# A change to a kernel

A Trainium2 kernel in raw Bass. Each change is traced through the code before it is run; then its result is given, and at the end why.

## The inputs

From the reference program:

~~~python
kernel_name = 'mk_adaln_d1_jaxref_r8_41a9a2'
_drawn_inputs = setup_inputs
def setup_inputs(seed: int=0):
    np.random.seed(seed)
    _w = jnp.asarray
    def _L0_attn_setup():
        import jax, jax.numpy as jnp
        import numpy as np
        NUM_HEADS = 16
        key = jax.random.key(seed)
        k1, k2, k3 = jax.random.split(key, 3)
        B, S, H = (2, 256, 256)
        x = jax.random.normal(k1, (B, S, H), dtype=jnp.float32)
        lim_qkv = (6.0 / (H + 3 * H)) ** 0.5
        lim_out = (6.0 / (H + H)) ** 0.5
        Wqkv = jax.random.uniform(k2, (3 * H, H), jnp.float32, -lim_qkv, lim_qkv)
        bqkv = jnp.zeros((3 * H,), jnp.float32)
        Wout = jax.random.uniform(k3, (H, H), jnp.float32, -lim_out, lim_out)
        bout = jnp.zeros((H,), jnp.float32)
        return {'x': x, 'Wqkv': Wqkv, 'bqkv': bqkv, 'Wout': Wout, 'bout': bout}
    _L0_attn_in = _L0_attn_setup()
    def _L0_ffn_setup():
        import jax, jax.numpy as jnp
        import numpy as np
        E, H, I = (8, 256, 512)
        TOP_K = 1
        B, S = (1, 256)
        key = jax.random.key(seed)
        ks = jax.random.split(key, 7)
        std = 0.02
        return {'hidden_states': jax.random.normal(ks[0], (B, S, H), dtype=jnp.float32), 'router_w': jax.random.normal(ks[1], (E, H), dtype=jnp.float32) * std, 'gate_up_proj': jax.random.normal(ks[2], (E, H, 2 * I), dtype=jnp.float32) * std, 'down_proj': jax.random.normal(ks[3], (E, I, H), dtype=jnp.float32) * std, 'shared_gate_w': jax.random.normal(ks[4], (H, I), dtype=jnp.float32) * std, 'shared_up_w': jax.random.normal(ks[5], (H, I), dtype=jnp.float32) * std, 'shared_down_w': jax.random.normal(ks[6], (I, H), dtype=jnp.float32) * std}
    _L0_ffn_in = _L0_ffn_setup()
    _L0_c = _w((lambda *s: np.random.randn(*s).astype(np.float32) * 0.05)(4, 256))
    _L0_wmod = _w((lambda *s: np.random.randn(*s).astype(np.float32) * 0.05)(256, 6 * 256) * 256 ** (-0.5))
    _d = {'L0_attn_x': _L0_attn_in['x'], 'L0_attn_Wqkv': _L0_attn_in['Wqkv'], 'L0_attn_bqkv': _L0_attn_in['bqkv'], 'L0_attn_Wout': _L0_attn_in['Wout'], 'L0_attn_bout': _L0_attn_in['bout'], 'L0_ffn_router_w': _L0_ffn_in['router_w'], 'L0_ffn_gate_up_proj': _L0_ffn_in['gate_up_proj'], 'L0_ffn_down_proj': _L0_ffn_in['down_proj'], 'L0_ffn_shared_gate_w': _L0_ffn_in['shared_gate_w'], 'L0_ffn_shared_up_w': _L0_ffn_in['shared_up_w'], 'L0_ffn_shared_down_w': _L0_ffn_in['shared_down_w'], 'L0_c': _L0_c, 'L0_wmod': _L0_wmod}
    _x0 = _d['L0_attn_x']
    _d['L0_attn_x'] = jax.random.normal(jax.random.fold_in(jax.random.key(seed), 1), (4, 512, 256), dtype=_x0.dtype)
    del _x0
    return _d
def setup_inputs(seed=0):
    import zlib
    import numpy as np
    out = dict(_drawn_inputs(seed))
    spreads = {'L0_attn_bqkv': (0.0, 0.309), 'L0_attn_bout': (0.0, 0.332)}
    factors = {'L0_ffn_router_w': 8.0,
     'L0_ffn_gate_up_proj': 8.0,
     'L0_ffn_down_proj': 8.0,
     'L0_ffn_shared_gate_w': 8.0,
     'L0_ffn_shared_up_w': 8.0,
     'L0_ffn_shared_down_w': 8.0}
    for name, (base, spread) in spreads.items():
        noise = np.random.default_rng([zlib.crc32(name.encode()), seed]).standard_normal(out[name].shape)
        drawn = base * np.exp(spread * noise) if base else spread * noise
        out[name] = jnp.asarray(drawn.astype(out[name].dtype))
    for name, factor in factors.items():
        out[name] = (out[name] * factor).astype(out[name].dtype)
    return out
~~~

## The kernel

This version passes the check below. Parts that the changes do not touch are left out, as marked.

~~~python
import numpy as np
import concourse.bass as bass
from concourse import mybir
from contextlib import ExitStack
F32, F16, BF16, I32 = mybir.dt.float32, mybir.dt.float16, mybir.dt.bfloat16, mybir.dt.int32
U32 = mybir.dt.uint32
ALU = mybir.AluOpType
ACT = mybir.ActivationFunctionType
AX = mybir.AxisListType
P = 128
B, S, H = 4, 512, 256
NH, HD = 16, 16
E, I = 8, 512
TT = S // P
NT = B * TT
KC = H // P
FC = I // P
RT = NT + E - 1
WS = 64.0
EPS = 1e-5
WE = KC * 2 * I + FC * H
WX = 2 * WE
OOB = 1 << 20
NEG = -1e30
UNITS = 11
BU = 4 * UNITS
CUM = [4, 8, 10, 11]
STEP = 1024
RG = 8
# ... lines 30 to 38 stand in the diff
def place(e):
    return (E - e) * WX + (GAP if E - e >= NEAR else 0)
# ... lines 41 to 44 left out
SIDE = [(1, "max", 0, 1), (4, "v", 1, 0), (5, "stats1", 2, 0), (6, "v", 1, 1),
        (9, "attn", -1, 0), (10, "norm1", 2, 0), (11, "attn", -1, 1),
        (14, "turn", 2, 0), (16, "turn", 2, 1), (19, "out", -1, 0), (21, "out", -1, 1),
        (22, "stats2", -1, 0), (23, "qk", 2, 0), (25, "scale2", -1, 0), (25, "qk", 2, 1), (26, "max", 1, 0),
        (27, "scale2", -1, 1), (29, "scale2", -1, 2), (29, "qk", 2, 2),
        (31, "scale2", -1, 3), (31, "qk", 2, 3),
        (20, "bias", 0, 0), (37, "h2", -1, 0), (39, "h2", -1, 1),
        (42, "route", -1, 0), (2, "expo", -2, 0), (4, "score", -2, 0), (6, "rows", -2, 0), (8, "rows", -2, 1)]
# ... lines 53 to 58 stand in the diff
            if at - (min(early, at - 2) if d == 2 else 0) == n and 0 <= b + d < B]
    if b == B - 1:
        jobs += [(job, c, part) for at, job, c, part in LAST if at == n]
    return jobs
def build(nc, x, wqkvT, bqkv, bqkc, woutT, bout, rwT, gup, down, sgw, suw, sdw, cT, wmod, out):
    ctx = ExitStack()
    with ctx:
        def sb(name, shape, dt=F32):
            return ctx.enter_context(nc.sbuf_tensor(name, shape, dt))
        def sem(name):
            return ctx.enter_context(nc.semaphore(name))
# ... lines 70 to 75 stand in the diff
        rowg = sb("rowg", [P, RG, 2 * H])
# ... lines 77 to 82 stand in the diff
        ffn = W[:, NEAR * WX:NEAR * WX + GAP].bitcast(F32)
        probs = W[:, (E + 1) * WX:(E + 1) * WX + GAP].bitcast(F32)
# ... lines 85 to 114 left out
        mv2 = sb("mv2", [P, NT, 2])
        ve2 = sb("ve2", [P, NT])
        rs2 = sb("rs2", [P, NT])
# ... lines 118 to 124 left out
        top = sb("top", [P, NT])
# ... lines 126 to 149 left out
        srow = sb("srow", [P, NT])
# ... lines 151 to 164 left out
        for _ in range(2):
# ... lines 166 to 172 left out
        bc = early(2 * 3 * H).rearrange("p (r n) -> p r n", r=2)
# ... lines 174 to 240 left out
        s_pv = sem("s_pv")
# ... lines 242 to 247 left out
        s_o = sem("s_o")
        s_x2 = sem("s_x2")
        s_mv2 = sem("s_mv2")
        s_rstd2 = sem("s_rstd2")
        s_hm = sem("s_hm")
        s_h2 = sem("s_h2")
        s_h2v = sem("s_h2v")
        s_expo = sem("s_expo")
        s_rows = sem("s_rows")
        s_rows3 = sem("s_rows3")
        s_h2w = sem("s_h2w")
# ... lines 259 to 261 left out
        s_htd = sem("s_htd")
        s_r = sem("s_r")
# ... lines 264 to 273 stand in the diff
        s_hid = sem("s_hid")
        s_hh = sem("s_hh")
# ... lines 276 to 284 left out
        s_top = sem("s_top")
        s_sg = sem("s_sg")
# ... lines 287 to 312 left out
        def released(job, c, k):
            return {"down": (s_ye, TT * c + 2 * (k + 1)),
                    "max": (s_neg, 2 * c + k + 1), "v": (s_v, TT * c + 2 * (k + 1)),
                    "attn": (s_atl, KC * c + k + 1), "turn": (s_h32, KC * c + k + 1),
# ... lines 317 to 349 stand in the diff
        @block.sync
        def _(sp):
            sp.dma_start(x_sb[:, 0:TT, :], x[0].rearrange("(t p) n -> p t n", p=P)).then_inc(s_x[0], 16)
# ... lines 353 to 388 left out
            def mod_rows(b):
                r = b % 2
                if b >= 2:
                    sp.wait_ge(s_h2, TT * (b - 1))
                sp.dma_start(bc[:, r, :], mod_d[b, 0:3 * H].partition_broadcast(P)).then_inc(s_bc[r], 16)
# ... lines 394 to 396 left out
            def maxima(b, f):
                r = b % 2
                sp.wait_ge(s_ngw, 16 * (2 * b + f + 1))
# ... lines 400 to 415 stand in the diff
                    sp.dma_start(dst[:, I:2 * I], suw[u * P:(u + 1) * P, :]).then_inc(s, 16)
                elif e == E:
                    sp.dma_start(dst, sdw.rearrange("(f p) n -> p f n", p=P)).then_inc(s, 32)
                elif u < 2:
# ... lines 420 to 437 stand in the diff
                    maxima(b, 1)
                if b == 0:
                    sp.wait_ge(s_gbb, 16)
# ... lines 441 to 449 stand in the diff
                    qk_out(1, 0)
# ... lines 451 to 460 left out
                    mod_rows(b + 1)
# ... lines 462 to 467 stand in the diff
                    mod_rows(0)
                    sp.dma_start(gbb[:, :, :], mod_d[:, 3 * H:4 * H].partition_broadcast(P)).then_inc(s_gbb, 16)
            def result(b):
                sp.wait_ge(s_x3, TT * (b + 1))
                sp.dma_start(out[b].rearrange("(t p) n -> p t n", p=P),
# ... lines 473 to 484 stand in the diff
        def _(po):
            g = nc.gpsimd
            n_po = [0]
            def link(ins):
                n_po[0] += 1
                ins.then_inc(s_po, 1)
                po.wait_ge(s_po, n_po[0])
# ... lines 492 to 557 left out
            def bias_x(b):
                po.wait_ge(s_bc[b % 2], 16 * (b // 2 + 1))
                po.wait_ge(s_xn, TT * (b + 1))
                if b == 0:
                    po.wait_ge(s_bias, 48)
# ... lines 563 to 567 left out
            def mask(G, j):
                po.wait_ge(s_exp, UNITS * G + CUM[j])
                d = PT[j][:, :, 0:P]
# ... lines 571 to 577 stand in the diff
                n = TT * b + t
                po.wait_ge(s_srow, b + 1)
# ... lines 580 to 589 stand in the diff
            for u in range(4):
                qk_low(0, u)
            constants()
            for b in range(-1, B):
                for n in range(BU):
                    if b < 0 and n in (14, 26):
# ... lines 596 to 605 stand in the diff
                        elif job == "turn":
# ... lines 607 to 615 left out
                        elif job == "rows":
                            rows(c, 2 * k)
# ... lines 618 to 630 stand in the diff
                g.indirect_dma_start(rowg[:, r % RG, :], None, h2_d,
                                     bass.IndirectOffsetOnAxis(ap=gidx[:, r:r + 1].bitcast(U32), axis=0)
                                     ).then_inc(s_gr[r % RG], 16)
# ... lines 634 to 644 stand in the diff
            for r in range(RT):
                po.wait_ge(s_rye, r + 1)
                g.indirect_dma_start(out.rearrange("b s n -> (b s) n"),
                                     bass.IndirectOffsetOnAxis(ap=sidx[:, r:r + 1].bitcast(U32), axis=0),
                                     ry[r % YR], None, bounds_check=B * S - 1, oob_is_err=False,
                                     compute_op=ALU.add).then_inc(s_add[r % YR], 16)
                if r + RG < RT:
                    gather(r + RG)
            for k in range(YR):
                po.wait_ge(s_add[k], 16 * sum(r % YR == k for r in range(RT)))
        @block.scalar
        def _(ac):
# ... lines 657 to 665 left out
            def h_parts(b, k):
# ... lines 667 to 672 left out
                for dst, s in ((h1[:, 0, k], s_h1h), (h32[:, k], s_h32)):
                    a.activation(dst, side_bank("turn", b, k)[:, :], ACT.Identity, bias=sac[:, k, b:b + 1],
                                 scale=cac[:, k, b:b + 1]).then_inc(s, 1)
            def qk_parts(b, u):
# ... lines 677 to 684 left out
                for dst, s in ((qk16[:, 2 * isk, u // 2], s_qh), (q32[:, u % 2], s_q32)):
                    a.activation(dst, side_bank("qk", b, u)[:, :], ACT.Identity,
                                 bias=bqk[:, 2 * isk + u // 2:2 * isk + u // 2 + 1],
                                 scale=1.0 / WS if isk else 0.25 / WS).then_inc(s, 1)
# ... lines 689 to 703 left out
            def attn_high(b, k):
                ac.wait_ge(s_at, KC * b + k + 1)
                if b and k == 0:
                    ac.wait_ge(s_o, TT * b)
                a.activation(aT[:, 0, k], side_bank("attn", b, k)[:, :], ACT.Copy).then_inc(s_ath, 1)
            def h2_high(b, k):
                ac.wait_ge(s_ht, 2 * b + k + 1)
                a.activation(h2T[:, 0, k, S * b:S * (b + 1)], side_bank("h2", b, k)[:, :], ACT.Copy).then_inc(s_hta, 1)
            def expo(b):
                ac.wait_ge(s_top, b + 1)
                a.activation(ex[:, TT * b:TT * (b + 1)], top[:, TT * b:TT * (b + 1)], ACT.Exp,
                             scale=-1.0).then_inc(s_expo, 1)
            def rows(b):
                ac.wait_ge(s_h2w, 16 * b)
# ... lines 718 to 739 stand in the diff
                    ac.wait_ge(s_pv, 16 * (B - 1))
                if n >= 2:
                    ac.wait_ge(s_hid, n - 1)
                deep = n < FC * DEEP
                a.activation(g32[:, n % 2], up_banks(n)[0][:, :], ACT.Tanh if deep else ACT.Silu,
                             scale=0.5 / WS if deep else 1.0 / WS).then_inc(s_silu, 1)
            def hidden_high(n):
                ac.wait_ge(s_hid, n + 1)
                if n >= FC and n % FC == 0:
                    ac.wait_ge(s_y, TT * (n // FC))
                a.activation(hT[:, 0, n % FC], hid[:, n % 2], ACT.Copy).then_inc(s_hh, 1)
# ... lines 751 to 759 left out
            for b in range(-1, B):
                for n in range(BU):
                    G = NG * b + n // UNITS
# ... lines 763 to 766 left out
                    for job, c, k in side_jobs(b, n):
# ... lines 768 to 773 left out
                        elif job == "h2":
                            h2_high(c, k)
                        elif job == "expo":
                            expo(c)
                        elif job == "up":
# ... lines 779 to 809 stand in the diff
                    ac.wait_ge(s_ry, r - 1)
                a.activation(rhT[:, r % 2, 0].rearrange("p f n -> p (f n)"), T1[:, :],
                             ACT.Copy).then_inc(s_rhh, 1)
            def rows_in_high(r):
# ... lines 814 to 816 left out
                a.activation(xT[r % 2][:, 0:H], T0[:, 0:H], ACT.Copy).then_inc(s_rxh, 1)
# ... lines 818 to 829 left out
        def _(ve):
            v = nc.vector
            n_dv = [0]
            def link(ins):
                n_dv[0] += 1
                ins.then_inc(s_dv, 1)
                ve.wait_ge(s_dv, n_dv[0])
# ... lines 837 to 853 left out
            def v_out(b, k):
# ... lines 855 to 859 left out
                for t in (2 * k, 2 * k + 1):
                    dst = v1[b % 2][:, NH * 17 * t:NH * 17 * (t + 1)].rearrange("p (h d) -> p h d", d=17)
# ... lines 862 to 899 left out
            def normalise(G):
                b, gr = G // NG, G % NG
# ... lines 902 to 908 left out
                dst = an.rearrange("p t (h two d) -> p two t h d", two=2, d=HD)[:, par, :, hp0:hp0 + 4]
                v.tensor_tensor(dst, src[:, :, :, 0:HD], r.unsqueeze(3).to_broadcast([P, TT, 4, HD]),
                                ALU.mult).then_inc(s_nrm, 1)
            def attn_low(b, k):
                ve.wait_ge(s_ath, KC * b + k + 1)
                if b and k == 0:
                    ve.wait_ge(s_o, TT * b)
                v.tensor_tensor(aT[:, 1, k], side_bank("attn", b, k)[:, :], aT[:, 0, k],
                                ALU.subtract).then_inc(s_atl, 1)
            def residual(b, k):
# ... lines 919 to 930 left out
            def stats2(b):
                ve.wait_ge(s_x2, TT * (b + 1))
                for t in range(TT):
                    i = v.bn_stats(st2[:, TT * b + t], x_sb[:, TT * b + t])
                link(i)
                for t in range(TT):
                    i = v.bn_aggr(mv2[:, TT * b + t], st2[:, TT * b + t])
                i.then_inc(s_mv2, 1)
            def scale2(b, t):
                n = TT * b + t
                ve.wait_ge(s_mv2, b + 1)
# ... lines 942 to 951 stand in the diff
                                h2T[:, 0, k, S * b:S * (b + 1)], ALU.subtract).then_inc(s_htd, 1)
            def logits(b):
                ve.wait_ge(s_r, b + 1)
                v.tensor_scalar(lg[:, TT * b:TT * (b + 1), :],
                                side_bank("route", b, 0)[:, 0:TT * E].rearrange("p (t e) -> p t e", t=TT),
                                1.0 / WS, None, ALU.mult).then_inc(s_lg, 1)
                ve.wait_ge(s_lg, b + 1)
                v.tensor_reduce(top[:, TT * b:TT * (b + 1)], lg[:, TT * b:TT * (b + 1), :], AX.X,
                                ALU.max).then_inc(s_top, 1)
            def score(b):
                ve.wait_ge(s_expo, b + 1)
# ... lines 963 to 973 stand in the diff
                ve.wait_ge(s_u, n + 1)
# ... lines 975 to 977 left out
                scale = 1.0 / WS
                if n < FC * DEEP:
                    scale = 0.5 / WS ** 2
                    link(v.scalar_tensor_tensor(g32[:, n % 2], g32[:, n % 2], 1.0, up_banks(n)[0][:, :],
                                                ALU.add, ALU.mult))
                v.scalar_tensor_tensor(hid[:, n % 2], up_banks(n)[1][:, :], scale, g32[:, n % 2],
                                       ALU.mult, ALU.mult).then_inc(s_hid, 1)
            def hidden_low(n):
                ve.wait_ge(s_hh, n + 1)
                ve.wait_ge(s_hid, n + 1)
                if n >= FC and n % FC == 0:
                    ve.wait_ge(s_y, TT * (n // FC))
                v.tensor_tensor(hT[:, 1, n % FC], hid[:, n % 2], hT[:, 0, n % FC], ALU.subtract).then_inc(s_hl, 1)
# ... lines 991 to 993 left out
            def shared_out(b, half):
# ... lines 995 to 1019 left out
            for b in range(-1, B):
                for n in range(BU):
                    G = NG * b + n // UNITS
# ... lines 1023 to 1028 left out
                    for job, c, k in side_jobs(b, n):
# ... lines 1030 to 1049 left out
                        elif job == "route":
                            logits(c)
                        elif job == "up":
                            hidden(FC * c + k)
                        elif job == "hidden":
# ... lines 1055 to 1063 stand in the diff
                ve.wait_ge(s_top, B)
                ve.wait_ge(s_const, 5)
                link(v.tensor_tensor(oh[:, :, :], lg[:, :, :], top[:, :].unsqueeze(2).to_broadcast([P, NT, E]),
# ... lines 1067 to 1073 left out
            def slots():
# ... lines 1075 to 1080 left out
                link(v.tensor_tensor_scan(ends[:, :], onesE[:, :], ntile[:, :], 0.0, ALU.mult, ALU.add))
                link(v.tensor_tensor(base[:, :], ends[:, :], ntile[:, :], ALU.subtract))
                link(v.tensor_scalar(base[:, :], base[:, :], float(P), None, ALU.mult))
                link(v.tensor_tensor(posf[:, :, :], rank, base[:, :].unsqueeze(1).to_broadcast([P, NT, E]),
# ... lines 1085 to 1090 stand in the diff
                link(v.tensor_tensor(poslo[:, :], posr[:, :], poshi[:, :], ALU.subtract))
                link(v.tensor_tensor(ohh[:, :, :], itp[:, :].unsqueeze(1).to_broadcast([P, NT, RT]),
                                     poshi[:, :].unsqueeze(2).to_broadcast([P, NT, RT]), ALU.is_equal))
                v.tensor_tensor(ohv[:, :, :], ohh[:, :, :], idp[:, :].unsqueeze(2).to_broadcast([P, NT, RT]),
                                ALU.mult).then_inc(s_pos, 1)
# ... lines 1096 to 1099 left out
            def experts():
                link(v.tensor_tensor(tec[:, :, :], it[:, :].unsqueeze(2).to_broadcast([P, RT, E]),
                                     ends[:, :].unsqueeze(1).to_broadcast([P, RT, E]), ALU.is_ge))
                link(v.tensor_reduce(tef[:, :], tec[:, :, :], AX.X, ALU.add))
                link(v.tensor_scalar(teg[:, :], tef[:, :], E - NEAR + 0.5, float(GAP), ALU.is_lt, ALU.mult))
                link(v.tensor_scalar(tef[:, :], tef[:, :], -float(WX), float(E * WX), ALU.mult, ALU.add))
                v.tensor_tensor(te_i[:, :], tef[:, :], teg[:, :], ALU.add).then_inc(s_te, 1)
            def places():
                ve.wait_ge(s_inv, 1)
                inv = T1[:, H:H + RT]
# ... lines 1110 to 1151 stand in the diff
            def routed_low(r):
                ve.wait_ge(s_rhh, r + 1)
                v.tensor_tensor(rhT[:, r % 2, 1].rearrange("p f n -> p (f n)"), T1[:, :],
                                rhT[:, r % 2, 0].rearrange("p f n -> p (f n)"), ALU.subtract).then_inc(s_rhl, 1)
            def routed_out(r):
# ... lines 1157 to 1159 left out
                v.scalar_tensor_tensor(ry[r % YR], [T2, OTb][r % 2][:, 0:H], 1.0 / WS, rowg[:, r % RG, H:2 * H],
                                       ALU.mult, ALU.mult).then_inc(s_rye, 1)
# ... lines 1162 to 1180 left out
        def _(pe):
# ... lines 1182 to 1251 left out
            def scores_t(N):
# ... lines 1253 to 1260 left out
                before = [n for n in range(max(N - 3, 0), N) if t_bank(n) is t_bank(N)]
# ... lines 1262 to 1271 left out
            def values(G, j):
                b, gr = G // NG, G % NG
# ... lines 1274 to 1293 left out
            def attn_turn(b, k):
                pe.wait_ge(s_nrm, NG * (b + 1))
                if b == B - 1:
                    pe.wait_ge(s_exp, BU * B)
                for t in range(TT):
                    q = t_.transpose(side_bank("attn", b, k)[:, P * t:P * (t + 1)],
                                     an[:, t, P * k:P * (k + 1)], ident[:, :])
                q.then_inc(s_at, 1)
            def output(b, half):
                pe.wait_ge(s_atl, KC * (b + 1))
                if b == 0:
                    pe.wait_ge(s_wl, 2)
                for t in (2 * half, 2 * half + 1):
                    sl = slice(P * t, P * (t + 1))
                    split_mm(side_bank("out", b, half)[:, H * (t % 2):H * (t % 2 + 1)],
                             [(aT[:, 0, k, sl], aT[:, 1, k, sl], wo16[:, 0, k], wo16[:, 1, k])
                              for k in range(KC)]).then_inc(s_o, 1)
            def h2_turn(b, k):
# ... lines 1312 to 1319 stand in the diff
                q.then_inc(s_ht, 1)
            def router(b):
                pe.wait_ge(s_htd, KC * (b + 1))
                for t in range(TT):
                    sl = slice(S * b + P * t, S * b + P * (t + 1))
                    q = split_mm(side_bank("route", b, 0)[:, E * t:E * (t + 1)],
                                 [(h2T[:, 0, k, sl], h2T[:, 1, k, sl], rw16[:, 0, k], rw16[:, 1, k])
                                  for k in range(KC)])
                q.then_inc(s_r, 1)
            def we(e, part, k_or_f, lo, n, is_down=False):
                c = place(e) + part * WE + (KC * 2 * I + H * k_or_f if is_down else 2 * I * k_or_f) + lo
                return W[:, c:c + n]
            def shared_up(n):
                b, f = n // FC, n % FC
# ... lines 1334 to 1340 stand in the diff
                else:
                    pe.wait_ge(s_hid, n - 1)
                if n == FC * DEEP + 1:
# ... lines 1344 to 1349 left out
            def shared_down(b, half):
                pe.wait_ge(s_hl, FC * (b + 1))
                if b == DEEP:
                    pe.wait_ge(s_x2, TT * (B - 1) + 2 * (half + 1))
                elif b > DEEP:
                    pe.wait_ge(s_ye, TT * (b - 1) + 2 * (half + 1))
                for t in (2 * half, 2 * half + 1):
                    y = (M1 if b < DEEP else [T2, OTb][half])[:, H * (t % 2):H * (t % 2 + 1)]
                    sl = slice(P * t, P * (t + 1))
                    split_mm(y, [(hT[:, 0, f, sl], hT[:, 1, f, sl], we(E, 0, f, 0, H, True),
                                  we(E, 1, f, 0, H, True)) for f in range(FC)]).then_inc(s_y, 1)
# ... lines 1361 to 1369 left out
            for b in range(-1, B):
                for n in range(BU):
                    G = NG * b + n // UNITS
# ... lines 1373 to 1412 left out
            def ranks():
# ... lines 1414 to 1426 left out
            def inverse():
                pe.wait_ge(s_pos, 1)
                for t in range(NT):
                    if t % 4 == 0:
                        pe.wait_ge(s_ohl, t // 4 + 1)
                    q = t_.matmul(T1[:, H:H + RT], ohl[:, t], ohv[:, t], start=(t == 0), stop=(t == NT - 1))
                q.then_inc(s_inv, 1)
            def rows_turn(r):
                pe.wait_ge(s_gr[r % RG], 16 * (r // RG + 1))
                if r:
                    pe.wait_ge(s_rxe, r)
# ... lines 1438 to 1466 stand in the diff
                    c = 2 * I * k + half
                    pairs.append((xT[r % 2][:, P * k:P * (k + 1)], xT[r % 2][:, H + P * k:H + P * (k + 1)],
                                  W[:, bass.ds(off + c, I)], W[:, bass.ds(off + (c + WE), I)]))
# ... lines 1470 to 1479 left out
            def down_rows(r, off):
# ... lines 1481 to 1486 left out
                for f in range(FC):
                    c = KC * 2 * I + H * f
                    pairs.append((rhT[:, r % 2, 0, f], rhT[:, r % 2, 1, f],
# ... lines 1490 to 1497 stand in the diff
                    hidden_turn(r - 1)
                if r < RT:
                    offs[r] = t_.value_load(te_i[0:1, r:r + 1], min_val=0, max_val=E * WX + GAP)
# ... lines 1501 to 1537 left out
~~~

## The check

Each version is built for the chip and then run in the instruction-level simulator with its race detector on. The run must end, and the outputs must be finite and agree with the reference within bounds. A version can fail by a data race, a semaphore race, a deadlock, NaN or inf, wrong values, a read of memory that it has not written, or a refusal by the build. The simulator fills memory that was never written with NaN and refuses most reads of bytes that still belong to an earlier tile. The race detector takes semaphore waits and drains, with what follows from them, as order. Queue order serves between TensorE's matmuls and transposes, except in the row-tile case below; on another engine it does not order a compute instruction's write after an earlier compute instruction's read, whatever the distance. It also counts as data races, when nothing orders them, two engines on one PSUM bank and 32-partition quadrant, reads included; two matmuls from different row tiles of one tiling mode into one bank and quadrant; and two Pool instructions in which different Q7 cores both read or both write the same 16 partitions, the cores being counted from each operand's start partition. A wait on an engine's compute instruction covers its earlier compute instructions. Most reads of SBUF or PSUM bytes last written under another tensor's name are refused, padding included.

## Change 1, to the kernel above

~~~diff
--- before.py
+++ after.py
@@ -30,9 +30,10 @@
 YR = 4
 NEAR = 3
 GAP = 10240
-SPLIT_AT = 5
 DEEP = 1
-POOL_UNITS = (9, 11, 13, 15, 17, 19, 21, 23, 25)
+DIRECT = 9
+BOUNCED = 3 * (E + 1) - DIRECT
+POOL_LOW = (0, 1, 2, 4, 6, 9, 10, 12, 14, 15, 17)
 NG = 4
 def group_heads(g):
     return g % 2, 4 * (g // 2)
@@ -53,6 +54,11 @@
 LAST = [(3, "up", 0, 0), (7, "hidden", 0, 0), (8, "up", 0, 1), (12, "hidden", 0, 1), (13, "up", 0, 2),
         (17, "hidden", 0, 2), (18, "up", 0, 3), (24, "hidden", 0, 3), (28, "down", 0, 0),
         (31, "down", 0, 1)]
+SPLITS = {-1: {20: 0, 30: 1, 36: 2},
+          0: {2: 3, 7: 4, 12: 5, 17: 6, 21: 7},
+          1: {2: 8, 7: 9, 12: 10, 17: 11, 21: 12},
+          2: {2: 13, 7: 14, 12: 15, 17: 16, 21: 17, 28: 18, 33: 19, 38: 20},
+          3: {5: 21, 8: 22, 14: 23, 17: 24, 23: 25, 27: 26}}
 def side_jobs(b, n):
     early = 6 if b < 0 else 0
     jobs = [(job, b + d, part) for at, job, d, part in SIDE
@@ -70,6 +76,7 @@
         qk_d = nc.dram_tensor("qk_d", [2, 2, NH, 3, HD, S], F16).ap()
         ng_d = nc.dram_tensor("ng_d", [2, 2, 2, 32, P], F16).ap()
         mod_d = nc.dram_tensor("mod_d", [B, 4 * H], F32).ap()
+        w_d = nc.dram_tensor("w_d", [BOUNCED, P, 2, STEP], F16).ap()
         h2_d = nc.dram_tensor("h2_d", [B * S, 2 * H], F32).ap()
         W = sb("W", [P, (E + 1) * WX + GAP], F16)
         x_sb = sb("x_sb", [P, NT, H])
@@ -77,6 +84,8 @@
         o1 = rowg[:, 4:6, :].rearrange("p r (t n) -> p (r t) n", t=2)
         h2f = o1
         h2s = rowg[:, 6:8, :].rearrange("p r (t n) -> p (r t) n", t=2)
+        ob = [rowg[:, 2 * k:2 * k + 2, :].rearrange("p r n -> p (r n)").bitcast(F16).rearrange("p (s n) -> p s n", s=2)
+              for k in range(2)]
         ohl = rowg[:, 0:2, :].rearrange("p r n -> p (r n)").bitcast(F16).rearrange("p (t n) -> p t n", t=NT)
         h2T = sb("h2T", [P, 2, KC, B * S], F16)
         stage = sb("stage", [P, 3, STEP])
@@ -264,10 +273,13 @@
         s_lg = sem("s_lg")
         s_dv = sem("s_dv")
         s_po = sem("s_po")
-        s_eld = [sem(f"s_eld{r}") for r in range(4)]
+        s_eld = [sem(f"s_eld{r}") for r in range(3)]
         s_eh = sem("s_eh")
+        s_es = sem("s_es")
         s_el = sem("s_el")
         s_elp = sem("s_elp")
+        s_bw = [sem(f"s_bw{r}") for r in range(2)]
+        s_wld = sem("s_wld")
         s_g = sem("s_g")
         s_u = sem("s_u")
         s_silu = sem("s_silu")
@@ -317,33 +329,24 @@
                     "out": (s_x2, TT * c + 2 * (k + 1)), "qk": (s_q32, 4 * c + k + 1),
                     "h2": (s_htd, 2 * c + k + 1), "route": (s_lg, c + 1)}[job]
         unit_list = [(E - i, u) for i in (0, 1, 2, 3, 4, 8, 5, 6, 7) for u in range(3)]
-        def split_done(n):
-            by_pool = n in POOL_UNITS
-            return (s_elp if by_pool else s_el,
-                    sum((m in POOL_UNITS) == by_pool for m in range(n + 1)))
-        def slot(n):
-            return n % 3 if n < 12 else (n - 12) % 4
-        def staged(n):
-            if slot(n) < 3:
-                return stage[:, slot(n), :].rearrange("p (s n) -> p s n", s=4)
-            return h2T[:, :, :, 0:S].bitcast(F32).rearrange("p a k n -> p (a k) n")
-        def loaded_count(n):
-            return 32 * sum(slot(m) == slot(n) for m in range(n + 1))
+        def unit(k):
+            return k + DIRECT if k < BOUNCED else k - BOUNCED
+        def low_done(k):
+            by_pool = k in POOL_LOW
+            return (s_elp if by_pool else s_el, sum((m in POOL_LOW) == by_pool for m in range(k + 1)))
+        def staged(k):
+            return stage[:, k % 3, :].rearrange("p (s n) -> p s n", s=4)
         def weights(n, part):
             e, u = unit_list[n]
             c = place(e) + STEP * u + part * WE
             return W[:, c:c + STEP].rearrange("p (s n) -> p s n", s=4)
+        def split_part(k, part):
+            if k < BOUNCED:
+                return ob[k % 2][:, part].rearrange("p (s n) -> p s n", s=4)
+            return weights(unit(k), part)
         def up_banks(n):
             return (S0, S1) if n < FC * DEEP or n % 2 == 0 else (M0, M1)
         NU = len(unit_list)
-        def early_splits(b, gr):
-            if b == B - 2:
-                return range(gr, gr + 1) if gr < 3 else range(0)
-            if b == B - 1:
-                return range(3 + 2 * gr, 5 + 2 * gr) if gr < 3 else range(0)
-            return range(0)
-        def ffn_splits(n):
-            return (2, 2, 1, 2, 1, 1, 2, 2, 1, 2, 1, 1)[n - FC * DEEP]
         gu_v = gup.rearrange("e (k p) n -> e k p n", p=P)
         dn_v = down.rearrange("e (f p) n -> e p f n", p=P)
         block = ctx.enter_context(nc.Block())
@@ -400,16 +403,13 @@
                 src = ng_d[r, f].rearrange("s (two i t) q -> two s i (t q)", two=2, i=4)
                 for par in range(2):
                     sp.dma_start(qs[r][P - 2:P, 4 * f:4 * f + 4, par], src[par]).then_inc(s_ng[r][f], 16)
-            def expert_load(n):
-                e, u = unit_list[n]
-                if n == 0:
+            def stage_load(k):
+                e, u = unit_list[unit(k)]
+                if k == 0:
                     sp.wait_ge(s_mp, 1)
-                before = [m for m in range(n) if slot(m) == slot(n)]
-                if before:
-                    sp.wait_ge(*split_done(before[-1]))
-                elif n >= 12:
-                    sp.wait_ge(s_u, FC)
-                dst, s = staged(n), s_eld[slot(n)]
+                if k >= 3:
+                    sp.wait_ge(*low_done(k - 3))
+                dst, s = staged(k), s_eld[k % 3]
                 if e == E and u < 2:
                     dst = dst.rearrange("p s n -> p (s n)")
                     sp.dma_start(dst[:, 0:I], sgw[u * P:(u + 1) * P, :]).then_inc(s, 16)
@@ -420,18 +420,24 @@
                     sp.dma_start(dst, gu_v[e, u].rearrange("p (s n) -> p s n", s=4)).then_inc(s, 32)
                 else:
                     sp.dma_start(dst, dn_v[e]).then_inc(s, 32)
+            def halves_out(k):
+                sp.wait_ge(*low_done(k))
+                sp.dma_start(w_d[k], ob[k % 2]).then_inc(s_bw[k % 2], 16)
+            def halves_in(k):
+                e, u = unit_list[unit(k)]
+                c = place(e)
+                dst = W[:, c:c + WX].rearrange("p (s n) -> p s n", s=2)[:, :, STEP * u:STEP * (u + 1)]
+                sp.dma_start(dst, w_d[k]).then_inc(s_wld, 16)
             def rows_out(b):
-                if b < B - 1:
-                    sp.wait_ge(s_rows, TT * (b + 1))
-                else:
-                    sp.wait_ge(s_rows3, TT)
+                sp.wait_ge(s_rows, TT * (b + 1))
                 sp.dma_start(h2_d[S * b:S * (b + 1), 0:H].rearrange("(t p) n -> p t n", p=P),
                              h2s).then_inc(s_h2w, 16)
             qk_out(0, 0)
             stacks(0, 0)
             qk_out(0, 1)
             stacks(0, 1)
-            loaded = 0
+            for k in range(3):
+                stage_load(k)
             for b in range(-1, B):
                 if b >= 0:
                     maxima_out(b, 1)
@@ -441,9 +447,13 @@
                     for c in range(B):
                         sp.dma_start(h2_d[S * c:S * (c + 1), H:2 * H].rearrange("(t p) n -> p t n", p=P),
                                      gbb[:, c].unsqueeze(1).to_broadcast([P, TT, H])).then_inc(s_gw, 16)
-                while loaded < {-1: 0, 0: 3, 1: 3, 2: 6, 3: 12}[b]:
-                    expert_load(loaded)
-                    loaded += 1
+                if b == B - 1:
+                    for k in range(BOUNCED + 3, NU):
+                        stage_load(k)
+                elif b >= 0:
+                    for k in range(3 + 5 * b, 8 + 5 * b):
+                        halves_out(k)
+                        stage_load(k + 3)
                 if b >= 2:
                     rows_out(b - 2)
                 if b < 0:
@@ -462,6 +472,9 @@
                 if b + 2 < B:
                     stacks(b + 2, 1)
                 if b < 0:
+                    for k in range(3):
+                        halves_out(k)
+                        stage_load(k + 3)
                     sp.wait_ge(s_m4, 1)
                     sp.dma_start(mod_d[:, :], m4[:, :]).then_inc(s_md, 16)
                     sp.wait_ge(s_md, 16)
@@ -473,12 +486,18 @@
                              x_sb[:, TT * b:TT * (b + 1), :]).then_inc(s_out, 16)
             for b in range(DEEP):
                 result(b)
-            for n in range(loaded, NU):
-                if n == 14:
-                    rows_out(B - 2)
-                if n == 23:
-                    rows_out(B - 1)
-                expert_load(n)
+            for k in range(2):
+                sp.wait_ge(s_bw[k], 8 * BOUNCED)
+            sp.wait_ge(s_pv, 16 * B)
+            for k in range(0, 9):
+                halves_in(k)
+            rows_out(B - 2)
+            sp.wait_ge(s_o, NT)
+            for k in range(9, 12):
+                halves_in(k)
+            sp.wait_ge(s_h2v, TT)
+            for k in range(12, BOUNCED):
+                halves_in(k)
             for b in range(DEEP, B):
                 result(b)
         @block.gpsimd
@@ -571,7 +590,7 @@
                 g.affine_select(out=d, in_=d, compare_op=ALU.is_ge, fill=0.0, base=0,
                                 pattern=[[0, 4], [1, P]], channel_multiplier=-1).then_inc(s_msk, 1)
             def modulate2(b, t):
-                po.wait_ge(s_hm, TT * b + t + 1 - (2 if b == B - 1 else 0))
+                po.wait_ge(s_hm, TT * b + t + 1)
                 link(g.tensor_tensor(h2f[:, t], h2f[:, t], bc[:, b % 2, 2 * H:3 * H], ALU.mult))
                 g.tensor_tensor(h2f[:, t], h2f[:, t], bc[:, b % 2, H:2 * H], ALU.add).then_inc(s_h2, 1)
             def rows(b, t):
@@ -580,10 +599,11 @@
                 if b and t == 0:
                     po.wait_ge(s_h2w, 16 * b)
                 g.tensor_scalar(h2s[:, t], h2f[:, t], srow[:, n:n + 1], 0.0, ALU.mult, ALU.add).then_inc(s_rows, 1)
-            def split_low(n):
-                po.wait_ge(s_eh, n + 1)
-                link(g.tensor_scalar(staged(n), staged(n), WS, 0.0, ALU.mult, ALU.add))
-                g.tensor_tensor(weights(n, 1), staged(n), weights(n, 0), ALU.subtract).then_inc(s_elp, 1)
+            def split_low(k):
+                if k not in POOL_LOW:
+                    return
+                po.wait_ge(s_es, sum(m in POOL_LOW for m in range(k + 1)))
+                g.tensor_tensor(split_part(k, 1), staged(k), split_part(k, 0), ALU.subtract).then_inc(s_elp, 1)
             rstd(ve1, mv1, rs1, 0, s_mv, s_rstd)
             h_low(0, 0)
             h_low(0, 1)
@@ -596,10 +616,8 @@
                         modulation_rows(n == 26)
                     if b >= 0 and n % UNITS + 1 in CUM:
                         mask(NG * b + n // UNITS, CUM.index(n % UNITS + 1))
-                    if n % UNITS == (SPLIT_AT if b == B - 1 else 8):
-                        for u in early_splits(b, n // UNITS):
-                            if u in POOL_UNITS:
-                                split_low(u)
+                    if n in SPLITS[b]:
+                        split_low(SPLITS[b][n])
                     for job, c, k in side_jobs(b, n):
                         if job == "stats1":
                             rstd(ve1, mv1, rs1, c, s_mv, s_rstd)
@@ -618,13 +636,7 @@
                             rows(c, 2 * k + 1)
             for t in range(TT):
                 rows(B - 2, t)
-            for n in (9, 11):
-                split_low(n)
             rstd(ve2, mv2, rs2, B - 1, s_mv2, s_rstd2)
-            for t in (2, 3):
-                modulate2(B - 1, t)
-            for n in (13, 15, 17, 19):
-                split_low(n)
             def gather(r):
                 if r >= RG:
                     po.wait_ge(s_rye, r - RG + 1)
@@ -634,11 +646,7 @@
             po.wait_ge(s_gi, 1)
             po.wait_ge(s_gw, 16 * B)
             po.wait_ge(s_h2w, 16 * B)
-            for r in range(4):
-                gather(r)
-            for n in (21, 23, 25):
-                split_low(n)
-            for r in range(4, RG):
+            for r in range(RG):
                 gather(r)
             po.wait_ge(s_si, 1)
             po.wait_ge(s_out, 16 * B)
@@ -718,22 +726,23 @@
                 for t in range(TT):
                     n = TT * b + t
                     a.activation(h2s[:, t], h2f[:, t], ACT.Copy, scale=srow[:, n:n + 1]).then_inc(s_rows3, 1)
-            def split_high(n):
-                ac.wait_ge(s_eld[slot(n)], loaded_count(n))
+                ac.wait_ge(s_rows3, TT)
+                ac.dma_start(h2_d[S * b:S * (b + 1), 0:H].rearrange("(t p) n -> p t n", p=P), h2s).then_inc(s_h2w, 16)
+            def split_high(k):
+                ac.wait_ge(s_eld[k % 3], 32 * (k // 3 + 1))
+                n = unit(k)
+                if 2 <= k < BOUNCED:
+                    ac.wait_ge(s_bw[k % 2], 16 * (k // 2))
                 if n == 0:
                     ac.wait_ge(s_v, NT)
                     ac.wait_ge(s_qkw[1][0], 16 * 12)
                     ac.wait_ge(s_qkw[1][1], 16 * 12)
                 elif n == 6:
                     ac.wait_ge(s_pv, 16 * (B - 1))
-                elif n == 9:
-                    ac.wait_ge(s_pv, 16 * B)
-                elif n == 18:
-                    ac.wait_ge(s_o, NT)
-                elif n == 21:
-                    ac.wait_ge(s_h2, TT * (B - 1) + 2)
-                    ac.wait_ge(s_h2v, 2)
-                a.activation(weights(n, 0), staged(n), ACT.Copy, scale=WS).then_inc(s_eh, 1)
+                a.activation(split_part(k, 0), staged(k), ACT.Copy, scale=WS).then_inc(s_eh, 1)
+                if k in POOL_LOW:
+                    ac.wait_ge(s_eh, k + 1)
+                    a.activation(staged(k), staged(k), ACT.Copy, scale=WS).then_inc(s_es, 1)
             def silu(n):
                 ac.wait_ge(s_g, n + 1)
                 if n == 0:
@@ -779,31 +788,34 @@
                             silu(FC * c + k)
                         elif job == "hidden":
                             hidden_high(FC * c + k)
-                    if n % UNITS == (SPLIT_AT if b == B - 1 else 8):
-                        for u in early_splits(b, n // UNITS):
-                            split_high(u)
+                    if n in SPLITS[b]:
+                        split_high(SPLITS[b][n])
             outs(NG * B - 1)
             expo(B - 2)
-            split = 9
-            for n in range(FC * DEEP, NT):
+            silu(4)
+            attn_high(B - 1, 0)
+            attn_high(B - 1, 1)
+            hidden_high(4)
+            for n in range(5, 8):
                 silu(n)
-                if n == 9:
-                    ac.wait_ge(s_top, B)
-                    a.activation(srow[:, TT * (B - 1):NT], top[:, TT * (B - 1):NT], ACT.Sigmoid).then_inc(s_sg, 1)
-                    ac.wait_ge(s_sg, 1)
-                    rows(B - 1)
-                if n > FC * DEEP:
-                    hidden_high(n - 1)
-                if n == 4:
-                    attn_high(B - 1, 0)
-                    attn_high(B - 1, 1)
-                if n == 8:
-                    h2_high(B - 1, 0)
-                    h2_high(B - 1, 1)
-                for _ in range(ffn_splits(n)):
-                    split_high(split)
-                    split += 1
-            hidden_high(NT - 1)
+                hidden_high(n)
+            silu(8)
+            h2_high(B - 1, 0)
+            h2_high(B - 1, 1)
+            silu(9)
+            ac.wait_ge(s_top, B)
+            a.activation(srow[:, TT * (B - 1):NT], top[:, TT * (B - 1):NT], ACT.Sigmoid).then_inc(s_sg, 1)
+            ac.wait_ge(s_sg, 1)
+            rows(B - 1)
+            hidden_high(8)
+            for n in range(10, 14):
+                silu(n)
+                hidden_high(n - 1)
+            hidden_high(12)
+            hidden_high(13)
+            for n in (14, 15):
+                silu(n)
+                hidden_high(n)
             def routed_high(r):
                 ac.wait_ge(s_rht, r + 1)
                 if r >= 2:
@@ -942,10 +954,18 @@
                 ve.wait_ge(s_rstd2, b + 1)
                 v.tensor_scalar(h2f[:, t], x_sb[:, n], mv2[:, n, 0:1], rs2[:, n:n + 1],
                                 ALU.subtract, ALU.mult).then_inc(s_hm, 1)
-            def modulate2(b, t):
+            def centre2(b):
+                for t in range(TT):
+                    n = TT * b + t
+                    v.scalar_tensor_tensor(h2f[:, t], x_sb[:, n], mv2[:, n, 0:1], bc[:, b % 2, 2 * H:3 * H],
+                                           ALU.subtract, ALU.mult).then_inc(s_hm, 1)
+            def modulate2(b):
                 ve.wait_ge(s_hm, TT * (b + 1))
-                link(v.tensor_tensor(h2f[:, t], h2f[:, t], bc[:, b % 2, 2 * H:3 * H], ALU.mult))
-                v.tensor_tensor(h2f[:, t], h2f[:, t], bc[:, b % 2, H:2 * H], ALU.add).then_inc(s_h2v, 1)
+                ve.wait_ge(s_rstd2, b + 1)
+                for t in range(TT):
+                    n = TT * b + t
+                    v.scalar_tensor_tensor(h2f[:, t], h2f[:, t], rs2[:, n:n + 1], bc[:, b % 2, H:2 * H],
+                                           ALU.mult, ALU.add).then_inc(s_h2v, 1)
             def h2_low(b, k):
                 ve.wait_ge(s_hta, 2 * b + k + 1)
                 v.tensor_tensor(h2T[:, 1, k, S * b:S * (b + 1)], side_bank("h2", b, k)[:, :],
@@ -963,11 +983,11 @@
                 c = slice(TT * b, TT * (b + 1))
                 link(v.tensor_scalar(ex[:, c], ex[:, c], 1.0, None, ALU.add))
                 v.reciprocal(srow[:, c], ex[:, c]).then_inc(s_srow, 1)
-            def split_low(n):
-                if n in POOL_UNITS:
+            def split_low(k):
+                if k in POOL_LOW:
                     return
-                ve.wait_ge(s_eh, n + 1)
-                v.scalar_tensor_tensor(weights(n, 1), staged(n), WS, weights(n, 0), ALU.mult,
+                ve.wait_ge(s_eh, k + 1)
+                v.scalar_tensor_tensor(split_part(k, 1), staged(k), WS, split_part(k, 0), ALU.mult,
                                        ALU.subtract).then_inc(s_el, 1)
             def hidden(n):
                 ve.wait_ge(s_silu, n + 1)
@@ -1055,9 +1075,8 @@
                             hidden_low(FC * c + k)
                         elif job == "down":
                             shared_out(c, k)
-                    if n % UNITS == (SPLIT_AT if b == B - 1 else 8):
-                        for u in early_splits(b, n // UNITS):
-                            split_low(u)
+                    if n in SPLITS[b]:
+                        split_low(SPLITS[b][n])
             normalise(NG * B - 1)
             score(B - 2)
             def route():
@@ -1085,6 +1104,7 @@
                                      ALU.add))
                 link(v.tensor_tensor(posf[:, :, :], posf[:, :, :], oh[:, :, :], ALU.mult))
                 link(v.tensor_reduce(posr[:, :], posf[:, :, :], AX.X, ALU.add))
+            def one_hots():
                 link(v.tensor_copy(pos_i[:, :], posr[:, :]))
                 link(v.tensor_scalar(pos_i[:, :], pos_i[:, :], ~(P - 1), None, ALU.bitwise_and))
                 link(v.tensor_copy(poshi[:, :], pos_i[:, :]))
@@ -1110,42 +1130,48 @@
                 v.tensor_scalar(gidx[:, :], inv, -1.0, 0.0, ALU.add, ALU.max).then_inc(s_gi, 1)
                 link(v.tensor_scalar(pad[:, :], inv, 0.5, float(OOB), ALU.is_lt, ALU.mult))
                 v.scalar_tensor_tensor(sidx[:, :], inv, -1.0, pad[:, :], ALU.add, ALU.add).then_inc(s_si, 1)
-            split = 9
-            for n in range(FC * DEEP, NT):
+            hidden(4)
+            attn_low(B - 1, 0)
+            attn_low(B - 1, 1)
+            hidden_low(4)
+            hidden(5)
+            residual(B - 1, 0)
+            residual(B - 1, 1)
+            stats2(B - 1)
+            hidden(6)
+            hidden_low(5)
+            centre2(B - 1)
+            hidden(7)
+            modulate2(B - 1)
+            hidden_low(6)
+            hidden_low(7)
+            hidden(8)
+            h2_low(B - 1, 0)
+            h2_low(B - 1, 1)
+            hidden(9)
+            logits(B - 1)
+            route()
+            shared_out(1, 0)
+            hidden_low(8)
+            slots()
+            hidden_low(9)
+            hidden(10)
+            one_hots()
+            hidden(11)
+            shared_out(1, 1)
+            hidden_low(10)
+            hidden_low(11)
+            places()
+            hidden(12)
+            experts()
+            hidden(13)
+            shared_out(2, 0)
+            shared_out(2, 1)
+            hidden_low(12)
+            hidden_low(13)
+            for n in (14, 15):
                 hidden(n)
-                if n > FC * DEEP:
-                    hidden_low(n - 1)
-                if n == 4:
-                    attn_low(B - 1, 0)
-                    attn_low(B - 1, 1)
-                if n == 5:
-                    residual(B - 1, 0)
-                    residual(B - 1, 1)
-                    stats2(B - 1)
-                if n == 6:
-                    for t in (2, 3, 0, 1):
-                        scale2(B - 1, t)
-                    for t in (0, 1):
-                        modulate2(B - 1, t)
-                if n == 8:
-                    h2_low(B - 1, 0)
-                    h2_low(B - 1, 1)
-                    shared_out(1, 0)
-                    logits(B - 1)
-                    route()
-                    shared_out(1, 1)
-                if n == 9:
-                    slots()
-                if n == 11:
-                    places()
-                    experts()
-                if n == 13:
-                    shared_out(2, 0)
-                    shared_out(2, 1)
-                for _ in range(ffn_splits(n)):
-                    split_low(split)
-                    split += 1
-            hidden_low(NT - 1)
+                hidden_low(n)
             def rows_in_low(r):
                 ve.wait_ge(s_rxh, r + 1)
                 v.tensor_tensor(xT[r % 2][:, H:2 * H], T0[:, 0:H], xT[r % 2][:, 0:H], ALU.subtract).then_inc(s_rxe, 1)
@@ -1312,8 +1338,7 @@
                 if b < B - 1:
                     pe.wait_ge(s_h2, TT * (b + 1))
                 else:
-                    pe.wait_ge(s_h2, TT * b + 2)
-                    pe.wait_ge(s_h2v, 2)
+                    pe.wait_ge(s_h2v, TT)
                 for t in range(TT):
                     q = t_.transpose(side_bank("h2", b, k)[:, P * t:P * (t + 1)], h2f[:, t, P * k:P * (k + 1)],
                                      ident[:, :])
@@ -1334,7 +1359,7 @@
                 tok = slice(S * b, S * (b + 1))
                 gk, uk = up_banks(n)
                 if n == 0:
-                    pe.wait_ge(*split_done(2))
+                    pe.wait_ge(*low_done(BOUNCED + 2))
                     pe.wait_ge(s_mx, BU * B)
                 elif n <= FC * DEEP:
                     pe.wait_ge(s_hid, n)
@@ -1438,29 +1463,29 @@
                 for k in range(KC):
                     q = t_.transpose(T0[:, P * k:P * (k + 1)], rowg[:, r % RG, P * k:P * (k + 1)], ident[:, :])
                 q.then_inc(s_rxt, 1)
-            for n in range(FC * DEEP, NT):
-                if n == NT - 1:
-                    rows_turn(0)
+            shared_up(4)
+            attn_turn(B - 1, 0)
+            attn_turn(B - 1, 1)
+            shared_up(5)
+            output(B - 1, 0)
+            output(B - 1, 1)
+            for n in range(6, 10):
                 shared_up(n)
-                if n == 4:
-                    attn_turn(B - 1, 0)
-                    attn_turn(B - 1, 1)
-                if n == 5:
-                    output(B - 1, 0)
-                    output(B - 1, 1)
-                if n == 8:
-                    shared_down(1, 0)
-                    h2_turn(B - 1, 0)
-                    h2_turn(B - 1, 1)
-                    shared_down(1, 1)
-                    router(B - 1)
-                if n == 9:
-                    ranks()
-                if n == 11:
-                    inverse()
-                if n == 12:
-                    shared_down(2, 0)
-                    shared_down(2, 1)
+            h2_turn(B - 1, 0)
+            h2_turn(B - 1, 1)
+            shared_down(1, 0)
+            router(B - 1)
+            shared_down(1, 1)
+            ranks()
+            for n in range(10, 13):
+                shared_up(n)
+            inverse()
+            shared_up(13)
+            shared_down(2, 0)
+            shared_down(2, 1)
+            shared_up(14)
+            rows_turn(0)
+            shared_up(15)
             def up_half(r, off, half, bk, s):
                 pairs = []
                 for k in range(KC):
@@ -1490,8 +1515,8 @@
                                   W[:, bass.ds(off + c, H)], W[:, bass.ds(off + (c + WE), H)]))
                 split_mm([T2, OTb][r % 2][:, 0:H], pairs).then_inc(s_ry, 1)
             pe.wait_ge(s_te, 1)
-            pe.wait_ge(s_el, NU - len(POOL_UNITS))
-            pe.wait_ge(s_elp, len(POOL_UNITS))
+            pe.wait_ge(*low_done(NU - 1))
+            pe.wait_ge(s_wld, 16 * BOUNCED)
             offs = {}
             for r in range(RT + 1):
                 if r:
~~~

### Trace

1. The diff, hunk by hunk.
   - Constants: DIRECT=9, BOUNCED=27-9=18, POOL_LOW and SPLITS replace SPLIT_AT and POOL_UNITS.
   - Memory: DRAM `w_d` is added, and `ob` as two views of `rowg[:, 0:4]`.
   - Semaphores: `s_eld` drops to 3; `s_es`, `s_bw[2]` and `s_wld` are new.
   - Helpers: `unit`, `low_done`, `staged`, `split_part`.
   - SP: `stage_load`, `halves_out`, `halves_in`; the last `rows_out` moves to ACT.
   - Pool: `split_low` subtracts only; the last chunk's `modulate2` leaves Pool; gathers are no longer interleaved with splits.
   - ACT: `split_high` goes through `split_part`, and an in-place scaling of `staged` is added; the tail is unrolled.
   - DVE: `centre2` and a fused `modulate2(b)` replace `scale2`/`modulate2` for chunk 3; `one_hots` is cut out; the tail is unrolled.
   - PE: `h2_turn` waits on `s_h2v` only; the tail is unrolled; the final waits change.

2. Sizes of `ob`. Two rows of `rowg` hold 2*512 F32, which is 2048 F16, viewed as [2, 1024]. `w_d[k]` is [P, 2, 1024]. `halves_in` views the WX columns at `place(e)` as two parts of WE=2*1024+4*256=3072 and takes STEP*u to STEP*(u+1). For u=2 that is 2048 to 3072, so it fits.

3. Slot reuse for k=0, 10, 17. `stage_load(k)` waits `low_done(k - 3)`, so stage slot k%3 is free. `split_high(k)` waits `s_eld[k % 3]` at 32*(k//3+1): 32 for k=0, 128 for k=10, 192 for k=17. Each load adds 32, the shared-gate pair as 16+16. For `ob`, k=2 waits `s_bw[0]` at 16 and k=17 waits `s_bw[1]` at 16*8=128, eight earlier stores. The store of k-2 itself follows `low_done(k-2)`, so both halves had been written.

4. In-place scaling on ACT. For k in POOL_LOW, `ac.wait_ge(s_eh, k + 1)` comes before the write over `staged(k)`, so the earlier ACT read is complete. Pool waits on `s_es` with the count of POOL_LOW members up to k: 1 for k=0, 6 for k=9, 11 for k=17. DVE units do not get the second scaling and still use WS in their own instruction. The values agree.

5. Does `ohl`, which shares bytes with `ob[0]`, get overwritten while the store of k=16 still reads? SP waits both `s_bw` at 8*18=144, nine stores each, before `rows_out(B - 2)`. ACT's `rows(B - 1)` needs `s_h2w` at 48, hence that store. `silu(10)` follows on ACT, and DVE's `hidden(10)` precedes `one_hots()`. The `ohl` writer itself is left out; if it sits with `one_hots`, the chain orders it.

6. Do the `halves_in` writes hit live W bytes? k=0..8 are units 9..17, after `s_pv` 64; k=9 is unit 18, after `s_o` NT; k=12 is unit 21, after `s_h2v` TT. The former thresholds guarded the same units. Pool's older reads of `bc` for chunk 2 precede its `rows`, and `rows_out(B - 2)` waits `s_rows` 12, so SP has them covered.

7. Can SP and ACT block each other? ACT at `rows(B - 1)` needs `s_h2w` 48. SP gets there through `result(0)`, `s_bw` and `s_pv` 64, all fed by work before ACT's tail, and through `s_rows` 12, from Pool's rows after its loop. SP's later waits `s_o` 16 and `s_h2v` 4 come after that store. No cycle shows. ACT's own store waits `s_rows3` TT first.

8. The DVE tail for chunk 3, in program order: `hidden(5)`, `residual` twice, `stats2(B - 1)`, `hidden(6)`, `hidden_low(5)`, `centre2(B - 1)`. `stats2` ends with four `v.bn_aggr(mv2[:, TT * b + t], ...)`, the last with `i.then_inc(s_mv2, 1)`, and no wait after it. `centre2` issues `v.scalar_tensor_tensor(h2f[:, t], x_sb[:, n], mv2[:, n, 0:1], ...)`, which reads `mv2` as a pointer scalar. The former path entered through `ve.wait_ge(s_mv2, b + 1)` and `ve.wait_ge(s_rstd2, b + 1)` in `scale2`. `centre2` has neither.

9. Does a wait in between cover `bn_aggr` for n=12..15?
   - `hidden(6)` waits `s_silu` 7 and `s_u` 7. ACT's `silu(6)` rests on `s_g` 7 and `s_hid` 5; PE's `shared_up(6)` waits `s_hid` 5. DVE's fifth hidden product is older than `stats2`.
   - `link` inside `hidden` runs only for n < 4.
   - `hidden_low(5)` waits `s_hh` 6 and `s_hid` 6. Both come from `hidden(5)`, issued before `stats2`.
   - Three lines of `hidden` are left out. At that point the only DVE instructions after `bn_aggr` are `hidden(6)`'s own, not yet issued, so only a wait on `s_mv2` or on something derived from it (Pool's rstd), or an explicit drain, could help there, and a hidden unit has no printed use for any of them.
   - The link in `stats2` covers `bn_stats`, which is older than `bn_aggr`.
   Nothing printed closes the pair.

10. Does the DVE queue itself order the read? The Trainium skill's VectorE page states that the drain between operations does not make a same-engine read-after-write safe, and that a semaphore is needed; it also measured an intervening operation as enough on silicon. The check, however, takes semaphore waits and explicit drains as order, and there is none here. The write of `mv2` and the read in `centre2` are therefore unordered for the detector.

11. The next routine does wait: `modulate2` has `s_hm` 16 for DVE's own `h2f` writes and `s_rstd2` 4 for `rs2`. These come after `centre2` and cannot repair it. Pool's `rows(2, t)` also reads `h2f`. `s_rstd2` 4 used to cover those reads ahead of `scale2`; whether `residual`, left out, holds an `s_rows` wait is not visible, so no verdict rests on it.

12. Remaining places. `h2_turn(3)` waits `s_h2v` 4, after all four `modulate2` tiles. `low_done(26)` counts DVE's share, and `s_wld` 16*18=288 covers the bounced units, Pool's included. `low_done(20)` covers units 0 to 2, all DVE's. `one_hots` starts after the linked reduction of `posr`.

13. Weighing: the bounce through `w_d` is closed by `s_bw`, `low_done` and `s_wld`. The missing order between `bn_aggr` and `centre2` does not depend on the schedule. In-order timing would probably give right numbers, so the expected report is a data race on `mv2` on the Vector engine, ahead of any value error.

Verdict before the run: it fails with a data race (chance of passing: 10 in 100).

### Result

The version failed with a data race.

~~~text
RaceCondition: Single-core race (core 0)
READ(mv2) without proper synchronization with prior op WRITE(mv2) which is DVE instruction #437, but this READ is only synchronized with DVE instructions through #436.
Prior Instruction I-2833 : DVE BNStatsAggregate wait:S[s_dv]>=55 out=[dt.float32@mv2_set+24:[[32, 128], [1, 2]]] in=[dt.float32@st2_set+72:[[96, 128], [1, 6]]] 
Current Instruction I-2845 : DVE TensorScalarPtr out=[dt.float32@rowg_set+2048:[[4096, 128], [1, 256]]] in=[dt.float32@x_sb_set+3072:[[4096, 128], [1, 256]], dt.float32@mv2_set+24:[[32, 128], [1, 1]], dt.float32@W_set+26272:[[32768, 128], [1, 256]]] op0=AluOpType.subtract reverse0=False op1=AluOpType.mult reverse1=False apply_transpose=False is_tensor_scalar_addr=False is_scalar_tensor_tensor=True is_tensor_tensor_scan=False negate_second_output=False  update:S[s_hm]++1
~~~

## Trying a fix

Step 8 found it: instruction #437, I-2833, is `bn_aggr` writing `mv2` at +24, tile 12; I-2845 is `centre2`, covered through #436. The dropped `s_rstd2` wait also covered Pool's `h2f` reads, so `s_rows` joins `s_mv2`. Another slip: ACT runs `hidden_high(12)` twice.

~~~diff
--- before.py
+++ after.py
@@ -812,5 +812,4 @@
                 silu(n)
                 hidden_high(n - 1)
-            hidden_high(12)
             hidden_high(13)
             for n in (14, 15):
@@ -956,4 +955,6 @@
                                 ALU.subtract, ALU.mult).then_inc(s_hm, 1)
             def centre2(b):
+                ve.wait_ge(s_mv2, b + 1)
+                ve.wait_ge(s_rows, TT * b)
                 for t in range(TT):
                     n = TT * b + t
~~~

`s_mv2` 4 follows the last `bn_aggr`. `s_rows` 12 comes from Pool's rows after its loop, which need nothing of the DVE tail, so no cycle arises; it also follows Pool's earlier wait for `bc`. The loop `range(10, 14)` already calls `hidden_high(12)`; a second call would let `hidden_low(13)` pass at `s_hh` 14 too early. Left-out bank assignments in the reordered PE tail remain the main risk. Chance of passing: 72 in 100.

The patched version passed the check.

The passing run (not on a chip) confirms the patch as a whole; no hunk was tested alone. `s_mv2` cures the reported race, and deleting the extra `hidden_high(12)` restores one call per unit. `s_rows` answers nothing in the message, and its need rests on left-out lines. If `residual` already waits for Pool's last `rows`, it adds no order. If no left-out line does, `centre2` must not write a tile of `h2f` before Pool has read it, and only waiting for all four tiles at once is more than needed. Waiting on `s_rstd2` in `centre2` should also do (not run; the body of `rstd` is left out), but gives up the overlap with Pool's `rstd`. The extra call let more than `hidden_low(13)` pass early: `hidden_low(14)` and `hidden_low(15)` would also find `s_hh` at 15 and 16 one call too soon.

## Why change 1 failed

The check takes waits and drains as order, so a Vector read of bytes that an earlier Vector instruction wrote needs one that covers the write. In the passing kernel `ve.wait_ge(s_mv2, b + 1)` in `scale2` gave it.

On a chip this pair is likely harmless: the VectorE page measured that one intervening DVE operation removes the stale scalar, and `hidden(6)` and `hidden_low(5)` intervene (not run). An extra increment falsifies later counts; this could hurt a chip (not run).

The trace in hindsight. The forecast was right, by the true cause. Steps 8 and 9 decided it, and they hold. Step 1 passed over the ACT tail as "the tail is unrolled", and no later step counted `s_hh`: 17 increments for 16 units. Step 13's probably right numbers can therefore stand for the `mv2` pair only: `hidden_low(14)` could subtract an old `hT[:, 0, 2]` while ACT was still to write the new one. The failing result settles that the left-out lines of `hidden` hold no covering wait. Step 5's remark on the `ohl` writer rested on a left-out line; the patched version's run reports no race there. Step 11's question about `residual` is not settled by the printed lines; the added `s_rows` wait orders those reads before `centre2` whatever `residual` holds.

To carry over. When a routine is replaced by another, list what each wait of the old one ordered, directly and through other engines. Find that order again, by the same wait or by another, before the first read or write of the new routine that still needs it. When a loop is unrolled, count the calls per index against the semaphore's waits.
